# Transformer layer with token memory, gated attention and soft mixture of experts

A Trainium2 kernel in raw Bass, and a series of changes to it. Each change is traced through the code, then its result is given.

The kernel runs one transformer layer on one core, with a separate instruction stream for the sync, Pool, tensor, scalar and vector engines inside one `nc.Block()`. Phases are separated by `meet`, which drains an engine, raises `barrier` and waits for all five engines. Inside a phase, named semaphores count tiles, and buffers with two or three slots are reused once the reader's count allows it. The Pool and vector engines order dependent instructions of their own through `link`, which raises a chain semaphore and waits for it. The last phase streams expert weights through a ring of three slots, turns hidden tiles on the tensor engine and adds the combined outputs into `res`, which the sync engine stores.

## The inputs

The reference program's inputs, by name, type and shape:

~~~text
x: int32 [2, 1024]
L0_tok_link_ids: int32 [8]
L0_tok_wte: float32 [50257, 192]
L0_tok_gamma: float32 [192]
L0_tok_beta: float32 [192]
L0_tok_W_proj: float32 [512, 192]
L0_tok_W_val: float32 [512, 192]
L0_tok_W_out: float32 [192, 512]
L0_tok_value_traces: float32 [8, 64, 64]
L0_attn_W_qkv: float32 [192, 576]
L0_attn_b_qkv: float32 [576]
L0_attn_W_proj: float32 [192, 192]
L0_attn_b_proj: float32 [192]
L0_attn_W_gp: float32 [192, 49]
L0_attn_alpha: float32 []
L0_ffn_phi: float32 [64, 16, 192]
L0_ffn_ln_g: float32 [64, 192]
L0_ffn_ln_b: float32 [64, 192]
L0_ffn_w1: float32 [64, 192, 384]
L0_ffn_b1: float32 [64, 384]
L0_ffn_w2: float32 [64, 384, 192]
L0_ffn_b2: float32 [64, 192]
~~~

## The kernel

This version passes the check below. Parts that the changes do not touch are left out, as marked.

~~~python
from contextlib import ExitStack
import concourse.bass as bass
from concourse import mybir
F32 = mybir.dt.float32
F32R = mybir.dt.float32r
I32 = mybir.dt.int32
ALU = mybir.AluOpType
ACT = mybir.ActivationFunctionType
AX = mybir.AxisListType.X
P = 128
def build(nc, a, out):
    NB, S = a["x"].shape
    D = a["L0_tok_wte"].shape[1]
    HD = a["L0_tok_W_proj"].shape[0]
    HEADS, DT, _ = a["L0_tok_value_traces"].shape
    G = a["L0_attn_W_gp"].shape[1]
    NE, NP, _ = a["L0_ffn_phi"].shape
    HID = a["L0_ffn_w1"].shape[2]
    NL = a["L0_tok_link_ids"].shape[0]
    DB = D - P
    Q = 64
    KT = S // P
    NT = NB * KT
    C = S // Q
    SLOTS = C + 1
    HP = HD // P
    PC = P + 3 * DB + 2
    CB1, CB2 = P, P + 2 * DB
    W2N = D + G + 1
    NS = NE * NP
    ST = NS // P
    EPT = P // NP
    GE = 4
    NG = NE // GE
    DH = D // 2
    HC = HID // P
    SCALE = float(D) ** -0.5
    TRACE_LR, TRACE_DECAY, ERASE_LR = 0.1, 0.99, 1.0
# ... lines 39 to 43 left out
    def sb(name, shape, dt=F32, where=None):
        return (where or ctx).enter_context(nc.sbuf_tensor(name, shape, dt))
    def sem(name):
        return ctx.enter_context(nc.semaphore(name))
    with ctx:
# ... lines 49 to 97 left out
        XH = sb("XH", [P, 2, NB * SLOTS * Q], F32R, front)
        XL = sb("XL", [P, 2, NB * SLOTS * Q], F32R, front)
# ... lines 100 to 174 left out
        RING = 3
# ... lines 176 to 178 left out
            b2r.append(sb(f"b2r{r}", [P, D]))
        hs = sb("hs", [P, 2, HID])
        hT = sb("hT", [P, 2, HC, P])
        ysb = sb("ysb", [P, 2, D])
        ys = sb("ys", [P, 2, NB, D])
        ct = sb("ct", [P, 2, KT, P])
        ys_dram = nc.dram_tensor("ys_dram", [NG, P, D], F32, kind="Internal").ap()
        ps = ctx.enter_context(nc.psum_tensor("ps", [P, 8, 512], F32))
        def bank(k, n=1):
            return ps[:, k:k + n, :].rearrange("p k c -> p (k c)")
        names = """in_ids in_tok in_mix in_attn in_phi barrier
            v_chain a_chain p_chain
            idsf_ready ids_permuted idx_ready maskp_ready mask_permuted mask_ready msum_ready count_ready
            cnt_ready wpt_ready setup_filled setup_taken ones_ready half_ready
            front_stats front_rstd xh_ready xT_filled xh_copied xl_ready q_filled q_squared q_normed q_fac
            qe_ready gram_done cprime_done cc_ready   traces_part tt_ready mix_done
            mm_ready xl_ones wn_ready
            h_filled h_stats h_rstd h_taken x1_ready x1T_filled x1h_ready x1l_ready pr_filled pr_taken
            g_gelu g_shifted g_exp gw_ready gwT_filled gwT_hi gwT_taken
            u_filled u_taken qp_filled qph_taken qpl_taken  alpha_exp
            s_filled gw_filled gw_copied z_ready e_ready et_filled et_copied_a et_copied_v o_filled o_taken
            norm_ready  ph_filled ph_copied ph_squared ph_summed ph_rsqrt ph_scaled ph_hi  ln_filled ln_taken
            f_stats f_rstd  x2t_ready x2T_filled x2h_ready x2l_ready l_filled  lmax_ready c_exp
            dT_filled dmax_ready d_exp d_filled d_copied_a d_copied_v xs_filled xs_sum xs_scaled xs_stats xs_rstd xs_norm xsT_filled
            xsT_ready xsT_ones
            hid_filled hid_gelu hT_filled hT_ready y_filled y_ready cT_filled cT_copied
            yp_filled yp_taken   stored""".split()
        m = {n: sem(n) for n in names}
        gathered = [sem(f"gathered{i}") for i in range(NB * (KT + 1))]
        ys_stored = [sem(f"ys_stored{i}") for i in range(2)]
        ys_loaded = [sem(f"ys_loaded{i}") for i in range(2)]
        w_loaded = [sem(f"w_loaded{r}") for r in range(RING)]
        ENGINES = 5
        def meet(eng, n):
            eng.drain().then_inc(m["barrier"], 1)
            eng.wait_ge(m["barrier"], ENGINES * n)
        block = ctx.enter_context(nc.Block())
        SETUP = ["wpA", "wpB1", "wpB2", "wqT", "wkT", "wvT3", "kA", "kB1", "kB2", "vA", "vB1", "vB2",
                 "wvA", "wvB", "woA", "woB", "bpA", "bpB", "nA", "nB1", "nB2"]
        at = {n: k for k, n in enumerate(SETUP)}
        def setup_bank(name):
            return bank(6 + at[name] % 2)
        @block.sync
        def _(sp):
# ... lines 223 to 226 left out
            sp.dma_start(ident[:], a["c_ident"]).then_inc(m["in_ids"], 16)
            sp.dma_start(links[:], a["L0_tok_link_ids"].unsqueeze(0).broadcast_to([P, NL])).then_inc(m["in_tok"], 16)
            sp.dma_start(valid[:], a["c_valid"]).then_inc(m["in_tok"], 16)
            sp.dma_start(gam[:], a["L0_tok_gamma"].unsqueeze(0).broadcast_to([P, D])).then_inc(m["in_tok"], 16)
            sp.dma_start(bet[:], a["L0_tok_beta"].unsqueeze(0).broadcast_to([P, D])).then_inc(m["in_tok"], 16)
            sp.dma_start(wp[:], a["L0_tok_W_proj"].rearrange("(t p) d -> p t d", p=P)).then_inc(m["in_tok"], 16)
            sp.dma_start(wqkA[:], a["L0_attn_W_qkv"][0:P, :]).then_inc(m["in_attn"], 16)
            sp.dma_start(wqkB[:], a["L0_attn_W_qkv"][P:D, :]).then_inc(m["in_attn"], 16)
# ... lines 235 to 237 left out
            for c, (lo, n) in enumerate(((0, P), (P, DB))):
                sp.dma_start(wpg[0:n, c, 0:D], a["L0_attn_W_proj"][lo:lo + n, :]).then_inc(m["in_attn"], 16)
                sp.dma_start(wpg[0:n, c, D:D + G], a["L0_attn_W_gp"][lo:lo + n, :]).then_inc(m["in_attn"], 16)
            sp.dma_start(bproj[:], a["L0_attn_b_proj"].unsqueeze(0).broadcast_to([P, D])).then_inc(m["in_attn"], 16)
            sp.dma_start(aw[:, 0:1], a["L0_attn_alpha"].broadcast_to([P, 1])).then_inc(m["in_attn"], 16)
            sp.dma_start(wv[:], a["L0_tok_W_val"].rearrange("(t p) d -> p t d", p=P)).then_inc(m["in_mix"], 16)
# ... lines 244 to 254 left out
            def load_group(g):
                r = g % RING
                e = slice(GE * g, GE * g + GE)
                sp.dma_start(w1r[r][0:DH, :, :, :],
                             a["L0_ffn_w1"][e].rearrange("e (c r) h -> r e c h", c=2)).then_inc(w_loaded[r], 16)
                sp.dma_start(w1r[r][DH:DH + 1, :, 1, :], a["L0_ffn_b1"][e].unsqueeze(0)).then_inc(w_loaded[r], 16)
                sp.dma_start(w2r[r][:], a["L0_ffn_w2"][e].rearrange("e (c r) d -> r e c d", c=HC)).then_inc(w_loaded[r], 16)
                for j in range(GE):
                    sp.dma_start(b2r[r][32 * j:32 * j + 32, :],
                                 a["L0_ffn_b2"][GE * g + j:GE * g + j + 1, :].broadcast_to([32, D])).then_inc(w_loaded[r], 16)
            load_group(0)
            meet(sp, 3)
            load_group(1)
            load_group(2)
            for g in range(NG):
# ... lines 270 to 275 left out
                if t >= 2 and g % 2 == 0:
                    sp.wait_ge(m["yp_filled"], NT * (t - 1))
                rows = slice((g % 2) * GE * NP, (g % 2 + 1) * GE * NP)
                y4 = ys_dram[g].rearrange("(j b s) d -> b j s d", b=NB, s=NP)
# ... lines 280 to 282 left out
            for i in range(NT):
                b, k = divmod(i, KT)
                sp.wait_ge(m["yp_taken"], NT * (ST - 1) + i + 1)
                for jj in range(2):
                    sp.dma_start(o4[b, :, 2 * k + jj, :], res[jj * Q:(jj + 1) * Q, i, :]).then_inc(m["stored"], 16)
            sp.wait_ge(m["stored"], 16 * 2 * NT)
        @block.gpsimd
        def _(pool):
            pc = [0]
            def link(ins):
                pc[0] += 1
                ins.then_inc(m["p_chain"], 1)
                pool.wait_ge(m["p_chain"], pc[0])
            nc.gpsimd.memset(ones[:], 1.0).then_inc(m["ones_ready"], 1)
            link(nc.gpsimd.memset(mhalf[:], -0.5))
            pool.wait_ge(m["idx_ready"], 1)
            for i in range(NB * (KT + 1)):
                nc.gpsimd.indirect_dma_start(
                    tok[:, i, :], None, a["L0_tok_wte"], bass.IndirectOffsetOnAxis(ap=idx[:, i:i + 1], axis=0)
                ).then_inc(gathered[i], 16)
            nc.gpsimd.memset(XL[DB:P, 1, :].bitcast(F32), 1.0).then_inc(m["xl_ones"], 1)
            pool.wait_ge(m["xl_ones"], 1)
            nc.gpsimd.memset(X1L[DB:P, 1, :].bitcast(F32), 1.0).then_inc(m["xl_ones"], 1)
            pool.wait_ge(m["xl_ones"], 2)
            def rsqrt(i, eps):
                link(nc.gpsimd.tensor_scalar(ve[:, i:i + 1], mv[:, i, 1:2], eps, None, ALU.add))
                return nc.gpsimd.tensor_tensor(rstd[:, i:i + 1], ve[:, i:i + 1], mhalf[:, 0:1], ALU.pow)
            def head_factors(i):
                pool.wait_ge(m["q_normed"], i + 1)
                link(nc.gpsimd.tensor_scalar(fac[:, i, :], ss[:, i, :], 1e-16, None, ALU.max))
                link(nc.gpsimd.tensor_tensor(fac[:, i, :], fac[:, i, :], mhalf[:, 0:HEADS], ALU.pow))
                nc.gpsimd.tensor_scalar(fac[:, i, :], fac[:, i, :], mask[:, i:i + 1], None, ALU.mult).then_inc(m["q_fac"], 1)
            pool.wait_ge(m["mask_ready"], 1)
            for s in range(NT + 4):
                if s < NT:
                    pool.wait_ge(m["front_stats"], s + 1)
                    link(rsqrt(s, 1e-5))
                    nc.gpsimd.tensor_scalar(rm[:, s:s + 1], rstd[:, s:s + 1], mask[:, s:s + 1], None,
                                            ALU.mult).then_inc(m["front_rstd"], 1)
                if 3 <= s < NT + 3:
                    head_factors(s - 3)
            def ln_factors(i, eps, done):
                link(rsqrt(i, eps))
                nc.gpsimd.tensor_scalar(nmr[:, i:i + 1], mv[:, i, 0:1], rstd[:, i:i + 1], -1.0,
                                        ALU.mult, ALU.mult).then_inc(done, 1)
            for i in range(NT):
                pool.wait_ge(m["h_stats"], i + 1)
                ln_factors(i, 1e-5, m["h_rstd"])
            meet(pool, 1)
            nc.gpsimd.memset(gw[:], 0.0).then_inc(m["half_ready"], 1)
            pool.wait_ge(m["ph_summed"], 1)
            link(nc.gpsimd.tensor_scalar(prs[:], pss[:], 1e-6, None, ALU.add))
            nc.gpsimd.tensor_tensor(prs[:].rearrange("p c k -> p (c k)"), prs[:].rearrange("p c k -> p (c k)"),
                                    mhalf[:, 0:2 * NP], ALU.pow).then_inc(m["ph_rsqrt"], 1)
            meet(pool, 2)
            nc.gpsimd.memset(xsT[DH:DH + 1, 1, :, :, :], 1.0).then_inc(m["xsT_ones"], 1)
            pool.wait_ge(m["xsT_ones"], 1)
            for b in range(NB):
                for k in range(KT):
                    i = b * KT + k
                    pool.wait_ge(m["f_stats"], i + 1)
                    ln_factors(i, 1e-5, m["f_rstd"])
                for t in range(ST):
                    pool.wait_ge(m["xs_stats"], b * ST + t + 1)
                    ln_factors(b * ST + t, 1e-5, m["xs_rstd"])
            meet(pool, 3)
        @block.tensor
        def _(pe):
            mm = nc.tensor.matmul
            def fill(name):
                k = at[name]
                if k >= 2:
                    pe.wait_ge(m["setup_taken"], k - 1)
                return setup_bank(name)
            def filled(ins):
                ins.then_inc(m["setup_filled"], 1)
            def permute(dst, src, n):
                for b in range(NB):
                    for jj in range(2):
                        last = mm(dst[jj * Q:(jj + 1) * Q, b * n:(b + 1) * n], ident[:, b * Q:(b + 1) * Q],
                                  src[:, jj:2 * n:2], start=True, stop=True)
                return last
            def product(dst, xH, xL, wAh, wAl, wB1, wB2):
                mm(dst, xH(0, P), wAh, start=True, stop=False)
                mm(dst, xH(0, P), wAl, start=False, stop=False)
                mm(dst, xL(0, P), wAh, start=False, stop=False)
                mm(dst, xH(1, P), wB1, start=False, stop=False)
                return mm(dst, xL(1, DB + 2), wB2, start=False, stop=True)
# ... lines 371 to 417 left out
            def slots(b, s):
                lo = (b * SLOTS + s) * Q
                return slice(lo, lo + P)
            gram = bank(4)[:, 0:HP * DT].rearrange("p (t c) -> p t c", t=HP)
            cpr = bank(5)
            def tok_T(i):
                pe.wait_ge(m["xh_ready"], i + 1)
                if i >= 2:
                    pe.wait_ge(m["xl_ready"], i - 1)
                d = bank(i % 2)
                nc.tensor.transpose(d[:, 0:P], xh[:, i % 3, 0:P], ident[:])
                nc.tensor.transpose(d[:, P:2 * P], xh[:, i % 3, P:P + 2 * DB], ident[:]).then_inc(m["xT_filled"], 1)
            def cprime(i):
                b, k = divmod(i, KT)
                nxt = b * (KT + 1) + k + 1
                pe.wait_ge(gathered[nxt], 16)
                mm(cpr[:, 0:D], xm[:, i % 3, 0:P], tok[:, nxt, :], start=(i == 0), stop=False, skip_group_check=True)
                mm(cpr[0:DB + 1, 256:256 + D], xm[:, i % 3, P:D + 1], tok[:, nxt, :], start=False, stop=False,
                   skip_group_check=True).then_inc(m["cprime_done"], 1)
            def q_proj(i):
                b, k = divmod(i, KT)
                pe.wait_ge(m["xl_ready"], i + 1)
                if i >= 2:
                    pe.wait_ge(m["qe_ready"], i - 1)
                c = slots(b, 2 * k + 1)
                product(bank(2 + i % 2), lambda h, n: XH[0:n, h, c], lambda h, n: XL[0:n, h, c],
                        wpAh[:], wpAl[:], wpB1[:], wpB2[:]).then_inc(m["q_filled"], 1)
            def grams(i):
                pe.wait_ge(m["qe_ready"], i + 1)
                for h in range(HEADS):
                    t, r = divmod(h, 2)
                    q = qe[:, i % 2, h * DT:(h + 1) * DT]
                    last = mm(gram[r * DT:(r + 1) * DT, t, :], q, q, start=(i == 0 and t == 0), stop=False,
                              skip_group_check=True)
                last.then_inc(m["gram_done"], 1)
# ... lines 453 to 493 left out
            def mixed(i):
                b, k = divmod(i, KT)
                if i >= 3:
                    pe.wait_ge(m["x1_ready"], i - 2)
                    pe.wait_ge(m["h_taken"], i - 2)
                c = slots(b, 2 * k)
                product(bank(i % 3)[:, 0:D], lambda h, n: XH[0:n, h, c], lambda h, n: XL[0:n, h, c],
                        nAh[:], nAl[:], nB1[:], nB2[:]).then_inc(m["h_filled"], 1)
            def x1_T(i):
                pe.wait_ge(m["x1_ready"], i + 1)
                if i >= 2:
                    pe.wait_ge(m["x1l_ready"], i - 1)
                d = bank(3 + i % 2)
                nc.tensor.transpose(d[:, 0:P], x1t[:, i % 3, 0:P], ident[:])
                nc.tensor.transpose(d[:, P:2 * P], x1t[:, i % 3, P:P + 2 * DB], ident[:]).then_inc(m["x1T_filled"], 1)
            def value_proj(i):
                pe.wait_ge(m["x1l_ready"], i + 1)
                if i >= 2:
                    pe.wait_ge(m["pr_taken"], i - 1)
                c = slice(i * P, (i + 1) * P)
                product(bank(5 + i % 2)[:, 0:W2N], lambda h, n: X1H[0:n, h, c], lambda h, n: X1L[0:n, h, c],
                        vAh[:], vAl[:], vB1[:], vB2[:]).then_inc(m["pr_filled"], 1)
# ... lines 516 to 623 left out
            def x2_T(i):
                pe.wait_ge(m["x2t_ready"], i + 1)
                if i >= 2:
                    pe.wait_ge(m["x2l_ready"], i - 1)
                d = bank(6 + i % 2)
                nc.tensor.transpose(d[:, 0:P], x2t[:, i % 2, 0:P], ident[:])
                nc.tensor.transpose(d[:, P:2 * P], x2t[:, i % 2, P:P + 2 * DB], ident[:]).then_inc(m["x2T_filled"], 1)
# ... lines 631 to 644 left out
            def logits_T(j):
                b, t = divmod(j, ST)
                if t >= 2:
                    pe.wait_ge(m["d_exp"], j - 1)
                for k in range(KT):
                    last = nc.tensor.transpose(bank(2 * (t % 2) + k // 4)[:, (k % 4) * P:(k % 4 + 1) * P],
                                               ls[:, k, t * P:(t + 1) * P], ident[:])
                last.then_inc(m["dT_filled"], 1)
# ... lines 653 to 674 left out
            def xs_T(j):
                pe.wait_ge(m["xs_norm"], j + 1)
                if j >= 1:
                    pe.wait_ge(m["xsT_ready"], j)
                d = bank(7)
                nc.tensor.transpose(d[0:DH, 0:P], xs[:, j % 2, 0:DH], ident[:])
                nc.tensor.transpose(d[0:DH, P:2 * P], xs[:, j % 2, DH:D], ident[:]).then_inc(m["xsT_filled"], 1)
# ... lines 682 to 716 left out
            def hidden_T(g):
                pe.wait_ge(m["hid_gelu"], g + 1)
                if g >= 1:
                    pe.wait_ge(m["hT_ready"], g)
                for c in range(HC):
                    last = nc.tensor.transpose(bank(1)[:, c * P:(c + 1) * P], hs[:, g % 2, c * P:(c + 1) * P], ident[:])
                last.then_inc(m["hT_filled"], 1)
            def expert_out(g):
                r = g % RING
                pe.wait_ge(m["hT_ready"], g + 1)
                if g >= 1:
                    pe.wait_ge(m["y_ready"], g)
                for c in range(HC):
                    for j in range(GE):
                        last = mm(bank(2)[32 * j:32 * j + 32, 0:D], hT[:, g % 2, c, 32 * j:32 * j + 32],
                                  w2r[r][:, j, c, :], start=(c == 0), stop=(c == HC - 1), tile_position=(0, 32 * j))
                last.then_inc(m["y_filled"], 1)
            def combine_T(u):
                t, b = divmod(u, NB)
                if u >= 1:
                    pe.wait_ge(m["cT_copied"], u)
                for k in range(KT):
                    last = nc.tensor.transpose(bank(3 + k // 4)[:, (k % 4) * P:(k % 4 + 1) * P],
                                               ec[:, b * KT + k, t * P:(t + 1) * P], ident[:])
                last.then_inc(m["cT_filled"], 1)
            def combine(u):
                t, b = divmod(u, NB)
                pe.wait_ge(m["cT_copied"], u + 1)
                pe.wait_ge(ys_loaded[t % 2], 16 * 2 * NB * (t // 2 + 1))
                for k in range(KT):
                    q = u * KT + k
                    if q >= 3:
                        pe.wait_ge(m["yp_taken"], q - 2)
                    mm(bank(5 + q % 3)[:, 0:D], ct[:, u % 2, k, :], ys[:, t % 2, b, :], start=True,
                       stop=True).then_inc(m["yp_filled"], 1)
            LAG = 4
            for s in range(NG + LAG + 1):
# ... lines 754 to 764 left out
        def _(act):
            sc = nc.scalar
            ac = [0]
            def link(ins):
                ac[0] += 1
                ins.then_inc(m["a_chain"], 1)
                act.wait_ge(m["a_chain"], ac[0])
            for s in range(NT + 4):
# ... lines 773 to 779 left out
                if 3 <= s < NT + 3:
                    i = s - 3
                    act.wait_ge(m["q_filled"], i + 1)
                    if i >= 2:
                        act.wait_ge(m["q_normed"], i - 1)
                    sc.activation(sq[:, i % 2, :], bank(2 + i % 2), ACT.Square).then_inc(m["q_squared"], 1)
            for s in range(NT + 3):
                if 1 <= s < NT + 1:
# ... lines 788 to 793 left out
                    sc.activation(x1t[:, i % 3, D:D + DB], d[:, P:D], ACT.Identity, bias=nmr[:, i:i + 1],
                                  scale=rstd[:, i:i + 1]).then_inc(m["x1_ready"], 1)
                if 2 <= s < NT + 2:
                    i = s - 2
# ... lines 798 to 800 left out
                if s >= 3:
                    i = s - 3
                    act.wait_ge(m["pr_filled"], i + 1)
                    sc.copy(pr[:, i, :], bank(5 + i % 2)[:, 0:W2N]).then_inc(m["pr_taken"], 1)
            meet(act, 1)
            logit = pr[:, :, D:D + G]
            sc.activation(logit, logit, ACT.Gelu).then_inc(m["g_gelu"], 1)
            for j in range(2 * (NT * P // 512)):
                blk, c0 = divmod(j, 2)
                act.wait_ge(m["qp_filled"], j + 1)
                sc.copy((qB if c0 else qAh)[:, blk * 512:(blk + 1) * 512], bank(j % 3)).then_inc(m["qph_taken"], 1)
                if j == 1:
                    act.wait_ge(m["g_shifted"], 1)
                    sc.activation(logit, logit, ACT.Exp).then_inc(m["g_exp"], 1)
                    sc.activation(aw[:, 1:2], aw[:, 0:1], ACT.Exp, scale=-1.0).then_inc(m["alpha_exp"], 1)
            for j in range(4):
                half, p8 = divmod(j, 2)
                act.wait_ge(m["ph_filled"], j + 1)
                sc.copy(phT[:, half, :].rearrange("d (n p) -> d p n", p=NP)[:, 8 * p8:8 * p8 + 8, :],
                        bank(3 + j % 2).rearrange("d (p n) -> d p n", n=NE)).then_inc(m["ph_copied"], 1)
            act.wait_ge(m["ph_copied"], 4)
            sc.activation(zz[:], phT[:], ACT.Square).then_inc(m["ph_squared"], 1)
            for j in range(NT // 4):
                act.wait_ge(m["gwT_filled"], j + 1)
                c = slice(j * 512, (j + 1) * 512)
                sc.copy(gP[0:DB, c], bank(6 + j % 2)[0:DB, :])
                sc.copy(gD[:, c], bank(6 + j % 2)).then_inc(m["gwT_hi"], 1)
            act.wait_ge(m["ph_scaled"], 1)
            sc.copy(phAh[:], phT[:, 0, :])
            sc.copy(phB[:], phT[:, 1, :]).then_inc(m["ph_hi"], 1)
            def group_weights(i):
                act.wait_ge(m["gw_filled"], i + 1)
                if i >= 1:
                    act.wait_ge(m["z_ready"], i)
                sc.copy(gws[:], bank(2, 2)).then_inc(m["gw_copied"], 1)
            def exps(i):
                act.wait_ge(m["norm_ready"], i + 1)
                sc.activation(zz[:, i % 2, :], zz[:, i % 2, :], ACT.Exp, bias=nmx[:, i:i + 1],
                              accum_out=rsum[:, i:i + 1]).then_inc(m["e_ready"], 1)
            def turn(i):
                act.wait_ge(m["et_filled"], 2 * i + 1)
                if i >= 1:
                    act.wait_ge(m["o_filled"], i)
                sc.copy(et[:, 0:KT // 2, :].rearrange("p k c -> p (k c)"), bank(4)).then_inc(m["et_copied_a"], 1)
            for s in range(NT + 1):
                if s >= 1:
                    exps(s - 1)
                    turn(s - 1)
                if s < NT:
                    group_weights(s)
            meet(act, 2)
            def x2_tile(i):
                act.wait_ge(m["f_rstd"], i + 1)
                if i >= 2:
                    act.wait_ge(m["x2T_filled"], i - 1)
                sc.activation(x2[:, i, :], res[:, i, :], ACT.Identity, bias=nmr[:, i:i + 1], scale=rstd[:, i:i + 1])
                sc.activation(x2t[:, i % 2, 0:D], res[:, i, :], ACT.Identity, bias=nmr[:, i:i + 1], scale=rstd[:, i:i + 1])
                sc.activation(x2t[:, i % 2, D:D + DB], res[:, i, P:D], ACT.Identity, bias=nmr[:, i:i + 1],
                              scale=rstd[:, i:i + 1]).then_inc(m["x2t_ready"], 1)
            def x2_hi(i):
                act.wait_ge(m["x2T_filled"], i + 1)
                if i >= 2:
                    act.wait_ge(m["l_filled"], i - 1)
                sc.copy(X2H[:, i % 2, :, :], bank(6 + i % 2)[:, 0:2 * P].rearrange("p (h c) -> p h c", h=2)
                        ).then_inc(m["x2h_ready"], 1)
            def c_exps(i):
                act.wait_ge(m["lmax_ready"], i + 1)
                sc.activation(ec[:, i, :], bank(2 * (i % 2), 2), ACT.Exp, bias=nmC[:, i:i + 1],
                              accum_out=rsC[:, i:i + 1]).then_inc(m["c_exp"], 1)
            for b in range(NB):
                for s in range(KT + 2):
# ... lines 872 to 877 left out
                for s in range(ST + 2):
                    j = b * ST + s
                    if s < ST:
# ... lines 881 to 886 left out
                        if j >= 1:
                            act.wait_ge(m["xs_filled"], j)
                        sc.copy(ds[:, 0:KT // 2, :].rearrange("p k c -> p (k c)"), bank(4)).then_inc(m["d_copied_a"], 1)
                    if 1 <= s < ST + 1:
                        q = j - 1
# ... lines 892 to 898 left out
            def gelus(g):
                act.wait_ge(m["hid_filled"], g + 1)
                if g >= 2:
                    act.wait_ge(m["hT_filled"], g - 1)
                sc.activation(hs[:, g % 2, :], bank(0)[:, 0:HID], ACT.Gelu).then_inc(m["hid_gelu"], 1)
            def c_turn(u):
                act.wait_ge(m["cT_filled"], u + 1)
                if u >= 2:
                    act.wait_ge(m["yp_filled"], KT * (u - 1))
                sc.copy(ct[:, u % 2].rearrange("p k c -> p (k c)"), bank(3, 2)).then_inc(m["cT_copied"], 1)
            LAG = 4
            for s in range(NG + LAG):
# ... lines 911 to 915 left out
        def _(dve):
            v = nc.vector
            vc = [0]
            def link(ins):
                vc[0] += 1
                ins.then_inc(m["v_chain"], 1)
                dve.wait_ge(m["v_chain"], vc[0])
            def bc(ap, shape):
                return ap.broadcast_to(shape)
            dve.wait_ge(m["in_ids"], 64)
# ... lines 926 to 930 left out
            link(v.tensor_tensor(eq[:], bc(idsf[:, 1:C + 1].unsqueeze(2), [P, C, NL]),
                                 bc(linkf[:].unsqueeze(1), [P, C, NL]), ALU.is_equal))
            link(v.tensor_reduce(maskP[:], eq[:], AX, ALU.max))
            v.tensor_tensor(maskP[:], maskP[:], valid[:], ALU.mult).then_inc(m["maskp_ready"], 1)
            dve.wait_ge(m["mask_permuted"], 1)
            v.tensor_copy(mask[:], bank(4)[:, 0:NT]).then_inc(m["mask_ready"], 1)
            dve.wait_ge(m["mask_ready"], 1)
            v.tensor_reduce(msum[:], mask[:], AX, ALU.add).then_inc(m["msum_ready"], 1)
            dve.wait_ge(m["count_ready"], 1)
            link(v.tensor_scalar(cnt[:, 0:1], bank(3)[:, 0:1], float(HEADS), 1.0, ALU.mult, ALU.max))
            link(v.reciprocal(cnt[:, 1:2], cnt[:, 0:1]))
            v.tensor_scalar(cnt[:, 2:3], cnt[:, 1:2], -TRACE_DECAY * ERASE_LR, None, ALU.mult)
            v.tensor_scalar(cnt[:, 3:4], cnt[:, 1:2], TRACE_LR, None, ALU.mult).then_inc(m["cnt_ready"], 1)
            v.tensor_tensor(wpt[:, :, 0:D], wp[:], bc(gam[:].unsqueeze(1), [P, HP, D]), ALU.mult)
            v.tensor_tensor(wpt[:, :, D:D + DB], wp[:, :, P:D], bc(gam[:, P:D].unsqueeze(1), [P, HP, DB]), ALU.mult)
            link(v.tensor_tensor(wpt[:, :, CB2:CB2 + DB], wp[:, :, P:D], bc(gam[:, P:D].unsqueeze(1), [P, HP, DB]), ALU.mult))
            link(v.tensor_tensor(wp[:], wp[:], bc(bet[:].unsqueeze(1), [P, HP, D]), ALU.mult))
            v.tensor_reduce(wpt[:, :, CB2 + DB:CB2 + DB + 1], wp[:].unsqueeze(2), AX, ALU.add)
            v.tensor_reduce(wpt[:, :, CB2 + DB + 1:PC], wp[:].unsqueeze(2), AX, ALU.add).then_inc(m["wpt_ready"], 1)
            def take(name):
                dve.wait_ge(m["setup_filled"], at[name] + 1)
                return setup_bank(name)
            def taken(ins):
                ins.then_inc(m["setup_taken"], 1)
            def f(ap):
                return ap.bitcast(F32)
            def form_p(pre, Ah, Al, B1, B2, n, copies=(None, None)):
                d = take(pre + "A")
                link(v.tensor_copy(Ah[:], d[:, 0:n]))
                if copies[0] is not None:
                    v.tensor_copy(copies[0], d[:, 0:n])
# ... lines 962 to 992 left out
            def stats(i):
                t = (i // KT) * (KT + 1) + i % KT
                dve.wait_ge(gathered[t], 16)
                link(v.bn_stats(st6[:, i, :], tok[:, t, :]))
                v.bn_aggr(mv[:, i, :], st6[:, i, :]).then_inc(m["front_stats"], 1)
            def normalise(i):
                t = (i // KT) * (KT + 1) + i % KT
                dve.wait_ge(m["front_rstd"], i + 1)
                if i >= 3:
                    dve.wait_ge(m["cprime_done"], i - 2)
                mean = mv[:, i, 0:1]
                v.tensor_scalar(xh[:, i % 3, 0:D], tok[:, t, :], mean, rstd[:, i:i + 1], ALU.subtract, ALU.mult)
# ... lines 1005 to 1022 left out
            def norms(i):
                dve.wait_ge(m["q_squared"], i + 1)
                v.tensor_reduce(ss[:, i, :], sq[:, i % 2, :].rearrange("p (h c) -> p h c", h=HEADS), AX,
                                ALU.add).then_inc(m["q_normed"], 1)
            def erase_q(i):
                dve.wait_ge(m["q_fac"], i + 1)
                if i >= 2:
                    dve.wait_ge(m["gram_done"], i - 1)
                v.tensor_tensor(qe[:, i % 2, :].rearrange("p (h c) -> p h c", h=HEADS),
                                bank(2 + i % 2).rearrange("p (h c) -> p h c", h=HEADS),
                                bc(fac[:, i, :].unsqueeze(2), [P, HEADS, DT]), ALU.mult).then_inc(m["qe_ready"], 1)
            dve.wait_ge(m["mask_ready"], 1)
            dve.wait_ge(m["xl_ones"], 1)
            for s in range(NT + 5):
                if 2 <= s < NT + 2:
# ... lines 1038 to 1044 left out
                if 1 <= s < NT + 1:
                    normalise(s - 1)
            dve.wait_ge(m["cprime_done"], NT)
            v.tensor_copy(cc[:, 0, :], bank(5)[:, 0:D])
            v.tensor_copy(cc[0:DB + 1, 1, :], bank(5)[0:DB + 1, 256:256 + D]).then_inc(m["cc_ready"], 1)
            dve.wait_ge(m["gram_done"], NT)
            dve.wait_ge(m["cnt_ready"], 1)
            v.scalar_tensor_tensor(r1[:], bank(4)[:, 0:HP * DT].rearrange("p (t c) -> p t c", t=HP), cnt[:, 2:3],
                                   bc(eyeP[:].unsqueeze(1), [P, HP, DT]), ALU.mult, ALU.add)
            taken(v.tensor_scalar(bs[:, 0, :], take("bpA"), cnt[:, 3:4], None, ALU.mult))
            taken(v.tensor_scalar(bs[0:DB, 1, :], take("bpB")[0:DB, :], cnt[0:DB, 3:4], None, ALU.mult))
            dve.wait_ge(m["traces_part"], 2 * HEADS)
            v.tensor_copy(tt[:], bank(2)[:, 0:HP * DT].rearrange("p (t c) -> p t c", t=HP)).then_inc(m["tt_ready"], 1)
            dve.wait_ge(m["mix_done"], 1)
            for t in range(HP):
                last = v.tensor_copy(mm_[:, t, :], bank(t // 2)[:, (t % 2) * 256:(t % 2) * 256 + D])
# ... lines 1061 to 1083 left out
            def q_lo(j):
                blk, c0 = divmod(j, 2)
                n = slice(blk * 512, (blk + 1) * 512)
                dve.wait_ge(m["qph_taken"], j + 1)
                if c0:
                    v.tensor_tensor(qB[DB:P, n], bank(j % 3)[DB:P, :], f(qB[DB:P, n]), ALU.subtract).then_inc(m["qpl_taken"], 1)
                else:
                    v.tensor_tensor(qAl[:, n], bank(j % 3), f(qAh[:, n]), ALU.subtract).then_inc(m["qpl_taken"], 1)
# ... lines 1092 to 1115 left out
            for b in range(NB):
                d = bank(b)[:, 0:D]
                dve.wait_ge(m["u_filled"], b + 1)
                link(v.tensor_scalar(uP[:, b, :], d, aw[:, 2:3], None, ALU.mult))
                v.scalar_tensor_tensor(uP[DB:P, b, :], d[DB:P, :], aw[DB:P, 2:3], f(uP[DB:P, b, :]), ALU.mult,
                                       ALU.subtract).then_inc(m["u_taken"], 1)
            dve.wait_ge(m["ph_rsqrt"], 1)
            for half in range(2):
                w = phT[:, half, :].rearrange("d (n p) -> d n p", p=NP)
                last = v.tensor_tensor(w, w, bc(prs[:, half, :].unsqueeze(1), [P, NE, NP]), ALU.mult)
            last.then_inc(m["ph_scaled"], 1)
            dve.wait_ge(m["ph_hi"], 1)
            v.tensor_tensor(phAl[:], phT[:, 0, :], f(phAh[:]), ALU.subtract)
            v.tensor_tensor(phB[DB:P, :], phT[DB:P, 1, :], f(phB[DB:P, :]), ALU.subtract)
            def z_tile(i):
                dve.wait_ge(m["gw_copied"], i + 1)
                dve.wait_ge(m["s_filled"], i + 1)
                if i >= 2:
                    dve.wait_ge(m["et_filled"], 2 * (i - 1))
                v.scalar_tensor_tensor(zz[:, i % 2, :], bank(0, 2), pr[:, i, W2N - 1:W2N], gws[:], ALU.add,
                                       ALU.mult).then_inc(m["z_ready"], 1)
                dve.wait_ge(m["z_ready"], i + 1)
                v.tensor_reduce(nmx[:, i:i + 1], zz[:, i % 2, :], AX, ALU.max, negate=True).then_inc(m["norm_ready"], 1)
            def turn(i):
                dve.wait_ge(m["et_filled"], 2 * i + 2)
                if i >= 1:
                    dve.wait_ge(m["o_filled"], i)
                v.tensor_copy(et[:, KT // 2:KT, :].rearrange("p k c -> p (k c)"), bank(5)).then_inc(m["et_copied_v"], 1)
            def weight(i):
                dve.wait_ge(m["e_ready"], i + 1)
                link(v.reciprocal(rinv[:, i:i + 1], rsum[:, i:i + 1]))
                link(v.tensor_scalar(cn[:, i:i + 1], rinv[:, i:i + 1], aw[:, 3:4], None, ALU.mult))
            def finish(i):
                d = bank(6 + i % 2)
                dve.wait_ge(m["o_filled"], i + 1)
                link(v.tensor_tensor(res[:, i, :], d[:, 256:256 + D], res[:, i, :], ALU.add))
                v.scalar_tensor_tensor(res[:, i, :], d[:, 0:D], cn[:, i:i + 1], res[:, i, :], ALU.mult,
                                       ALU.add).then_inc(m["o_taken"], 1)
# ... lines 1154 to 1162 left out
            v.memset(f(X2L[DB:P, :, 1, :]), 1.0)
            def f_stats(i):
                link(v.bn_stats(st6[:, i, :], res[:, i, :]))
                v.bn_aggr(mv[:, i, :], st6[:, i, :]).then_inc(m["f_stats"], 1)
            def x2_lo(i):
                dve.wait_ge(m["x2h_ready"], i + 1)
                d = bank(6 + i % 2)
                if i >= 2:
                    dve.wait_ge(m["l_filled"], i - 1)
                v.tensor_tensor(X2L[:, i % 2, 0, :], d[:, 0:P], f(X2H[:, i % 2, 0, :]), ALU.subtract)
                v.tensor_tensor(X2L[0:DB, i % 2, 1, :], d[0:DB, P:2 * P], f(X2H[0:DB, i % 2, 1, :]), ALU.subtract
                                ).then_inc(m["x2l_ready"], 1)
            def l_tile(i):
                b, k = divmod(i, KT)
                dve.wait_ge(m["l_filled"], i + 1)
                if b and k == 0:
                    dve.wait_ge(m["dT_filled"], ST * b)
                d = bank(2 * (i % 2), 2)
                link(v.tensor_reduce(nmC[:, i:i + 1], d, AX, ALU.max, negate=True))
                v.tensor_copy(ls[:, k, :], d).then_inc(m["lmax_ready"], 1)
            for b in range(NB):
                for s in range(KT + 2):
# ... lines 1185 to 1192 left out
                for s in range(ST + 2):
# ... lines 1194 to 1202 left out
                    if 1 <= s < ST + 1:
                        q = j - 1
                        dve.wait_ge(m["d_exp"], q + 1)
                        v.reciprocal(ciD[:, q:q + 1], csD[:, q:q + 1]).then_inc(m["xs_sum"], 1)
                        dve.wait_ge(m["xs_scaled"], q + 1)
                        link(v.bn_stats(st6[:, q, :], xs[:, q % 2, :]))
                        v.bn_aggr(mv[:, q, :], st6[:, q, :]).then_inc(m["xs_stats"], 1)
                        dve.wait_ge(m["xs_rstd"], q + 1)
                        v.tensor_scalar(xs[:, q % 2, :], xs[:, q % 2, :], rstd[:, q:q + 1], nmr[:, q:q + 1], ALU.mult,
                                        ALU.add).then_inc(m["xs_norm"], 1)
                    if s >= 2:
                        q = j - 2
                        bq_, t = divmod(q, ST)
                        dve.wait_ge(m["xsT_filled"], q + 1)
                        for half in range(2):
                            e = slice(EPT * t, EPT * (t + 1))
                            dst = xsT[0:DH, half, e, bq_, :]
                            src = bank(7)[0:DH, half * P:(half + 1) * P].rearrange("d (e s) -> d e s", s=NP)
                            link(v.tensor_tensor(dst, src, bc(lnT[:, half, e].unsqueeze(2), [DH, EPT, NP]), ALU.mult))
                            last = v.tensor_tensor(dst, dst, bc(lnT[:, 2 + half, e].unsqueeze(2), [DH, EPT, NP]), ALU.add)
                        last.then_inc(m["xsT_ready"], 1)
            v.reciprocal(riC[:], rsC[:])
            meet(dve, 3)
            def h_turn(g):
                dve.wait_ge(m["hT_filled"], g + 1)
                if g >= 2:
                    dve.wait_ge(m["y_filled"], g - 1)
                v.tensor_copy(hT[:, g % 2].rearrange("p c r -> p (c r)"), bank(1)[:, 0:HC * P]).then_inc(m["hT_ready"], 1)
            def y_bias(g):
                dve.wait_ge(m["y_filled"], g + 1)
                if g >= 2:
                    dve.wait_ge(ys_stored[g % 2], 16 * (g // 2))
                v.tensor_tensor(ysb[:, g % 2, :], bank(2)[:, 0:D], b2r[g % RING][:], ALU.add).then_inc(m["y_ready"], 1)
            def add_up(u):
                t, b = divmod(u, NB)
                for k in range(KT):
                    q, i = u * KT + k, b * KT + k
                    dve.wait_ge(m["yp_filled"], q + 1)
                    if t:
                        dve.wait_ge(m["yp_taken"], NT * (t - 1) + i + 1)
                    v.scalar_tensor_tensor(res[:, i, :], bank(5 + q % 3)[:, 0:D], riC[:, i:i + 1], res[:, i, :],
                                           ALU.mult, ALU.add).then_inc(m["yp_taken"], 1)
            LAG = 4
            for s in range(NG + LAG + 1):
                if LAG <= s < NG + LAG:
                    add_up(s - LAG)
                if s < NG:
                    h_turn(s)
                    dve.wait_ge(w_loaded[s % RING], 16 * (3 + GE) * (s // RING + 1))
                    y_bias(s)
INPUTS = ["x", "L0_tok_link_ids", "L0_tok_wte", "L0_tok_gamma", "L0_tok_beta", "L0_tok_W_proj", "L0_tok_W_val",
          "L0_tok_W_out", "L0_tok_value_traces", "L0_attn_W_qkv", "L0_attn_b_qkv", "L0_attn_W_proj",
          "L0_attn_b_proj", "L0_attn_W_gp", "L0_attn_alpha", "L0_ffn_phi", "L0_ffn_ln_g", "L0_ffn_ln_b",
          "L0_ffn_w1", "L0_ffn_b1", "L0_ffn_w2", "L0_ffn_b2"]
def kernel(**inputs):
    import numpy as np
    import concourse.bacc as bacc
    from concourse.bass_utils import run_bass_kernel_spmd as run
    nc = bacc.Bacc("TRN2", target_bir_lowering=False, num_devices=1)
    arrays, args = {}, {}
# ... lines 1263 to 1269 left out
    for n, v in data.items():
        arrays[f"in_{n}"] = v
        args[n] = nc.dram_tensor(f"in_{n}", v.shape, mybir.dt.from_np(v.dtype), kind="ExternalInput").ap()
    out = nc.dram_tensor("out", [nb, s, d], F32, kind="ExternalOutput").ap()
# ... lines 1274 to 1277 left out
~~~

## The check

Each version is built for the chip and then run in the instruction-level simulator with its race detector on. The run must end, and the outputs must be finite and agree with the reference within bounds. A version can fail by a data race (a PSUM bank conflict among them), a semaphore race, a deadlock, NaN or inf, wrong values, a read of memory that it has not written, or a refusal by the build. The simulator fills memory that was never written with NaN and refuses most reads of bytes that still belong to an earlier tile.

## Change 1, to the kernel above

This one passes the check and is taken as given; a later change starts from it.

~~~diff
--- before.py
+++ after.py
@@ -191,18 +191,18 @@
             idsf_ready ids_permuted idx_ready maskp_ready mask_permuted mask_ready msum_ready count_ready
             cnt_ready wpt_ready setup_filled setup_taken ones_ready half_ready
             front_stats front_rstd xh_ready xT_filled xh_copied xl_ready q_filled q_squared q_normed q_fac
-            qe_ready gram_done cprime_done cc_ready   traces_part tt_ready mix_done
+            qe_ready gram_done cprime_done cc_ready bprime_done bs_ready traces_part tt_ready mix_done
             mm_ready xl_ones wn_ready
             h_filled h_stats h_rstd h_taken x1_ready x1T_filled x1h_ready x1l_ready pr_filled pr_taken
             g_gelu g_shifted g_exp gw_ready gwT_filled gwT_hi gwT_taken
-            u_filled u_taken qp_filled qph_taken qpl_taken  alpha_exp
+            u_filled u_taken qp_filled qph_taken qpl_taken alpha_in alpha_exp alpha_ready
             s_filled gw_filled gw_copied z_ready e_ready et_filled et_copied_a et_copied_v o_filled o_taken
-            norm_ready  ph_filled ph_copied ph_squared ph_summed ph_rsqrt ph_scaled ph_hi  ln_filled ln_taken
-            f_stats f_rstd  x2t_ready x2T_filled x2h_ready x2l_ready l_filled  lmax_ready c_exp
+            norm_ready c_ready ph_filled ph_copied ph_squared ph_summed ph_rsqrt ph_scaled ph_hi ph_lo ln_filled ln_taken
+            f_stats f_rstd x2_ready x2t_ready x2T_filled x2h_ready x2l_ready l_filled l_copied lmax_ready c_exp
             dT_filled dmax_ready d_exp d_filled d_copied_a d_copied_v xs_filled xs_sum xs_scaled xs_stats xs_rstd xs_norm xsT_filled
             xsT_ready xsT_ones
             hid_filled hid_gelu hT_filled hT_ready y_filled y_ready cT_filled cT_copied
-            yp_filled yp_taken   stored""".split()
+            yp_filled yp_taken out_ready ric_ready stored""".split()
         m = {n: sem(n) for n in names}
         gathered = [sem(f"gathered{i}") for i in range(NB * (KT + 1))]
         ys_stored = [sem(f"ys_stored{i}") for i in range(2)]
@@ -853,7 +853,8 @@
                 act.wait_ge(m["f_rstd"], i + 1)
                 if i >= 2:
                     act.wait_ge(m["x2T_filled"], i - 1)
-                sc.activation(x2[:, i, :], res[:, i, :], ACT.Identity, bias=nmr[:, i:i + 1], scale=rstd[:, i:i + 1])
+                sc.activation(x2[:, i, :], res[:, i, :], ACT.Identity, bias=nmr[:, i:i + 1], scale=rstd[:, i:i + 1]
+                              ).then_inc(m["x2_ready"], 1)
                 sc.activation(x2t[:, i % 2, 0:D], res[:, i, :], ACT.Identity, bias=nmr[:, i:i + 1], scale=rstd[:, i:i + 1])
                 sc.activation(x2t[:, i % 2, D:D + DB], res[:, i, P:D], ACT.Identity, bias=nmr[:, i:i + 1],
                               scale=rstd[:, i:i + 1]).then_inc(m["x2t_ready"], 1)
@@ -1221,7 +1222,7 @@
                             link(v.tensor_tensor(dst, src, bc(lnT[:, half, e].unsqueeze(2), [DH, EPT, NP]), ALU.mult))
                             last = v.tensor_tensor(dst, dst, bc(lnT[:, 2 + half, e].unsqueeze(2), [DH, EPT, NP]), ALU.add)
                         last.then_inc(m["xsT_ready"], 1)
-            v.reciprocal(riC[:], rsC[:])
+            v.reciprocal(riC[:], rsC[:]).then_inc(m["ric_ready"], 1)
             meet(dve, 3)
             def h_turn(g):
                 dve.wait_ge(m["hT_filled"], g + 1)
~~~

## Change 2, on top of change 1

~~~diff
--- before.py
+++ after.py
@@ -1245,6 +1245,9 @@
                                            ALU.mult, ALU.add).then_inc(m["yp_taken"], 1)
             LAG = 4
             for s in range(NG + LAG + 1):
+                if s < NG:
+                    if s == 0:
+                        dve.wait_ge(w_loaded[0], 16 * (3 + GE))
                 if LAG <= s < NG + LAG:
                     add_up(s - LAG)
                 if s < NG:
~~~

The change makes the vector engine wait for the full count of `w_loaded[0]` at the top of the first iteration of its last loop, ahead of `h_turn(0)`. Two things are to be checked: whether `load_group(0)` brings `w_loaded[0]` to `16 * (3 + GE)` without needing later vector work, and whether the wait before `h_turn(0)` closes no cycle with `hidden_T` or `gelus`.

`load_group(0)` issues seven DMAs on `w_loaded[0]`: the `w1` block, the `b1` row, the `w2` block and `GE` = 4 pieces of `b2r`. Each adds 16, so the semaphore reaches 112, and the new wait asks for `16 * (3 + GE)`, also 112. The sources are kernel inputs, and `load_group` contains no wait. The sync engine issues it ahead of `meet(sp, 3)`. The vector engine reaches the new wait behind `meet(dve, 3)`, which needs 15 barrier increments, three from each engine. The seven DMAs are already issued by then, and the count fills without vector work.

At `g` = 0, `gelus` waits only for `hid_filled` and `hidden_T` only for `hid_gelu`; their waits on `hT_filled` and `hT_ready` begin at `g >= 2` and `g >= 1`. Neither needs a vector step of this loop before `h_turn(0)`. `add_up` is skipped at `s` = 0 because `LAG` is 4. The new wait hangs on DMA alone, so it closes no cycle.

Verdict: it passes the check.

Result: the version passed the check.

## Change 3, to the kernel above

~~~diff
--- before.py
+++ after.py
@@ -336,7 +336,6 @@
                                     mhalf[:, 0:2 * NP], ALU.pow).then_inc(m["ph_rsqrt"], 1)
             meet(pool, 2)
             nc.gpsimd.memset(xsT[DH:DH + 1, 1, :, :, :], 1.0).then_inc(m["xsT_ones"], 1)
-            pool.wait_ge(m["xsT_ones"], 1)
             for b in range(NB):
                 for k in range(KT):
                     i = b * KT + k
~~~

The change removes the Pool engine's own wait on `xsT_ones` after the memset of row `DH` of `xsT`, while the memset keeps its increment. Two things are to be checked: whether every tensor-engine read of that row comes after the memset completes, through `meet(pool, 3)` or otherwise, and whether no instruction before that barrier touches the bytes the memset writes.

The memset of `xsT[DH:DH + 1, 1, :, :, :]` stands ahead of `meet(pool, 3)`, which drains Pool before it raises `barrier`, so an engine past the third barrier finds the row written. `X2H` takes 128 rows from the transpose of `x2t[:, i % 2, P:P + 2 * DB]`, so `DB` is 64, `D` 192 and `DH` 96. The vector engine writes `xsT[0:DH, half, e, bq_, :]`, partitions 0 to 95, and the memset writes partition 96. These bytes do not meet.

What breaks is Pool's own queue. Behind the memset it waits only for `f_stats`, a vector count, and then issues `tensor_scalar(ve[:, i:i + 1], ...)` over 128 partitions. The Trainium skill's "GPSIMD Engine Reference" says that consecutive Pool instructions are no barrier between Q7 cores. It gives core k partitions 16k to 16k + 15 of every instruction, and these count from the access's start partition, so the one-row memset is core 0's, which reaches partitions 96 to 111. Core 6 writes that slice for `ve`, has no share of the memset and can start while core 0 still writes. Though the bytes differ, two cores then write the same 16 partitions with no order between them, which is a data race.

Verdict: it fails with a data race.

Result: the version failed with a data race.

~~~text
RaceCondition: Serialization hazard (Pool instruction with Q7 core 0 writing SBUF partitions 96-111 then Pool instruction with Q7 core 6 writing SBUF partitions 96-111): the earlier instruction is Pool instruction #175 and engine Pool is only synchronized with Pool instructions through #174 when the current instruction issues; two Q7 cores both reading, or both writing, the same 16 SBUF partitions at the same time can corrupt data and hang the Pool engine (seen on trn2 hardware). Make the Pool engine wait for the earlier instruction's completion before it issues the current one.
Earlier instruction:
I-695 :  PL Memset wait:S[barrier]>=10 out=[dt.float32@xsT_set+395264:[[4096, 1], [1, 2048]]] mode=Const constant=1065353216  update:S[xsT_ones]++1
Current instruction:
[cut]
~~~

## Change 4, to the kernel above

~~~diff
--- before.py
+++ after.py
@@ -301,9 +301,7 @@
                     tok[:, i, :], None, a["L0_tok_wte"], bass.IndirectOffsetOnAxis(ap=idx[:, i:i + 1], axis=0)
                 ).then_inc(gathered[i], 16)
             nc.gpsimd.memset(XL[DB:P, 1, :].bitcast(F32), 1.0).then_inc(m["xl_ones"], 1)
-            pool.wait_ge(m["xl_ones"], 1)
             nc.gpsimd.memset(X1L[DB:P, 1, :].bitcast(F32), 1.0).then_inc(m["xl_ones"], 1)
-            pool.wait_ge(m["xl_ones"], 2)
             def rsqrt(i, eps):
                 link(nc.gpsimd.tensor_scalar(ve[:, i:i + 1], mv[:, i, 1:2], eps, None, ALU.add))
                 return nc.gpsimd.tensor_tensor(rstd[:, i:i + 1], ve[:, i:i + 1], mhalf[:, 0:1], ALU.pow)
~~~

The change removes both Pool waits on `xl_ones`, so the memsets of `XL` and `X1L` issue back to back and Pool continues without waiting for either. Two things are to be checked: whether the vector engine's wait for `xl_ones` at 1 guarantees that the `XL` memset has completed, and whether the ones in `X1L` are ordered before `value_proj` reads them.

The `XL` memset raises `xl_ones` first, the `X1L` memset second. Each Q7 core takes Pool instructions in FIFO order, and an instruction completes when all eight cores are done, so a value of 1 still means that the `XL` ones are written. `X1L`'s memset stands ahead of `ln_factors(i, 1e-5, m["h_rstd"])`, whose `nmr` and `rstd` feed the activation raising `x1_ready`; `value_proj` lies far behind. Between the memsets every core keeps the same slice, since both start at `DB`.

The break comes at Pool's next instruction. `2 * DB` transposed columns fill 128 rows, so `DB` is 64 and the `X1L` memset covers partitions 64 to 127. Dealt from the start partition, 64 to 79 falls to core 0. Pool then waits for `mask_ready` and `front_stats`, raised by the vector engine, whose wait on `xl_ones` ahead of `front_stats` asks for 1 only. `tensor_scalar(ve[:, i:i + 1], ...)` in `rsqrt(0, 1e-5)` spans 128 partitions, so core 4 writes 64 to 79. Core 4 has no share of the memset, and nothing makes it wait for core 0, so two cores can write the same 16 partitions at once: a data race.

Verdict: it fails with a data race.

Result: the version failed with a data race.

~~~text
RaceCondition: Serialization hazard (Pool instruction with Q7 core 0 writing SBUF partitions 64-79 then Pool instruction with Q7 core 4 writing SBUF partitions 64-79): the earlier instruction is Pool instruction #26 and engine Pool is only synchronized with Pool instructions through #25 when the current instruction issues; two Q7 cores both reading, or both writing, the same 16 SBUF partitions at the same time can corrupt data and hang the Pool engine (seen on trn2 hardware). Make the Pool engine wait for the earlier instruction's completion before it issues the current one.
Earlier instruction:
I-394 :  PL Memset out=[dt.float32@X1L_set+264192:[[4096, 64], [1, 2048]]] mode=Const constant=1065353216  update:S[xl_ones]++1
Current instruction:
[cut]
~~~
